# Cross-adapter image term moved to split float32r operands, with its staging and the third raw slot placed in the sum buffers

A Trainium2 kernel in raw Bass, reviewed for correctness before it was run.

## The reference

~~~python
import numpy as np
import jax
import jax.numpy as jnp
def _softmax(x, axis=-1):
    return jax.nn.softmax(x, axis=axis)
def _gelu(x):
    return jax.nn.gelu(x, approximate=True)
def _silu(x):
    return jax.nn.silu(x)
def _sigmoid(x):
    return jax.nn.sigmoid(x)
def _layernorm(x, axis=-1, eps=1e-05):
    m = jnp.mean(x, axis=axis, keepdims=True)
    v = jnp.var(x, axis=axis, keepdims=True)
    return (x - m) / jnp.sqrt(v + eps)
def _scatter_add(tgt, idx, src, axis=0):
    return tgt.at[idx].add(src)
def _segment_sum(src, seg, n):
    return jax.ops.segment_sum(src, seg, n)
kernel_name = 'mk_cond_resid_d2_seqx_r2_60581c'
def setup_inputs(seed: int=0):
    np.random.seed(seed)
    _w = jnp.asarray
    def _rec_inputs():
        import jax
        import jax.numpy as jnp
        _rk = jax.random.key(seed)
        x = -7.109e-05 + 0.9999 * jax.random.normal(jax.random.fold_in(_rk, 1), (8, 512, 2048), jnp.float32)
        _lenS = 512 - jax.random.randint(jax.random.fold_in(_rk, 7), (8,), 0, max(1, 512 // 4) + 1, jnp.int32)
        _lenS2 = 512 - jax.random.randint(jax.random.fold_in(_rk, 8), (8,), 0, max(1, 512 // 4) + 1, jnp.int32)
        itok_B_4_50 = jax.random.randint(jax.random.fold_in(_rk, 11), (8,), 4, 51, jnp.int32)
        itok_B_0_23 = jax.random.randint(jax.random.fold_in(_rk, 12), (8,), 0, 24, jnp.int32)
        return (x, itok_B_4_50, itok_B_0_23)
    x, itok_B_4_50, itok_B_0_23 = _rec_inputs()
    def _L0_cond_setup():
        import jax, jax.numpy as jnp
        import numpy as np
        RANK = 16
        ALPHA = 16.0
        SCALING = ALPHA / RANK
        key = jax.random.key(seed)
        k1, k2, k3, k4 = jax.random.split(key, 4)
        batch, n_tok, d_in, d_out, n_adapters, rank = (8, 1024, 2048, 2048, 64, RANK)
        x = jax.random.normal(k1, (batch, n_tok, d_in), dtype=jnp.float32)
        A = jax.random.normal(k2, (n_adapters, d_out, rank), dtype=jnp.float32) * 0.02
        B = jax.random.normal(k3, (n_adapters, rank, d_in), dtype=jnp.float32)
        adapter_ids = jax.random.randint(k4, (batch,), 0, n_adapters, dtype=jnp.int32)
        return {'x': x, 'A': A, 'B': B, 'adapter_ids': adapter_ids}
    _L0_cond_all = _L0_cond_setup()
    _L0_cond_in = {k: v for k, v in _L0_cond_all.items() if k in ('A', 'B')}
    del _L0_cond_all
    def _L1_cond_setup():
        import jax, jax.numpy as jnp
        import numpy as np
        R = 16
        ALPHA = 32
        SCALING = ALPHA / R
        SLOTS = 32
        IN_F = 2048
        OUT_F = 2048
        B, T = (8, 512)
        key = jax.random.key(seed)
        k1, k2, k3, k4, k5, k6 = jax.random.split(key, 6)
        x = jax.random.normal(k1, (B, T, IN_F), dtype=jnp.float32)
        adapter_mapping = jax.random.randint(k2, (B,), 0, SLOTS, dtype=jnp.int32)
        W = jax.random.normal(k3, (OUT_F, IN_F), dtype=jnp.float32) * 0.02
        b = jax.random.normal(k4, (OUT_F,), dtype=jnp.float32) * 0.02
        lora_As = jax.random.normal(k5, (SLOTS, IN_F, R), dtype=jnp.float32) * 0.02
        lora_Bs = jax.random.normal(k6, (SLOTS, R, OUT_F), dtype=jnp.float32) * 0.02
        return {'x': x, 'adapter_mapping': adapter_mapping, 'W': W, 'b': b, 'lora_As': lora_As, 'lora_Bs': lora_Bs}
    _L1_cond_all = _L1_cond_setup()
    _L1_cond_in = {k: v for k, v in _L1_cond_all.items() if k in ('W', 'b', 'lora_As', 'lora_Bs')}
    del _L1_cond_all
    return {'x': x, 'itok_B_4_50': itok_B_4_50, 'itok_B_0_23': itok_B_0_23, 'L0_cond_A': _L0_cond_in['A'], 'L0_cond_B': _L0_cond_in['B'], 'L1_cond_W': _L1_cond_in['W'], 'L1_cond_b': _L1_cond_in['b'], 'L1_cond_lora_As': _L1_cond_in['lora_As'], 'L1_cond_lora_Bs': _L1_cond_in['lora_Bs']}
def reference(x, itok_B_4_50, itok_B_0_23, L0_cond_A, L0_cond_B, L1_cond_W, L1_cond_b, L1_cond_lora_As, L1_cond_lora_Bs):
    import jax
    import jax.numpy as jnp
    def _L0_cond_ref(x, A, B, adapter_ids):
        import jax, jax.numpy as jnp
        import numpy as np
        RANK = 16
        ALPHA = 16.0
        SCALING = ALPHA / RANK
        B_req = B[adapter_ids]
        A_req = A[adapter_ids]
        Bx = jnp.einsum('bni,bri->bnr', x, B_req)
        out = jnp.einsum('bnr,bor->bno', Bx, A_req)
        return out * SCALING
    def _L1_cond_ref(x, adapter_mapping, W, b, lora_As, lora_Bs):
        import jax, jax.numpy as jnp
        import numpy as np
        R = 16
        ALPHA = 32
        SCALING = ALPHA / R
        SLOTS = 32
        IN_F = 2048
        OUT_F = 2048
        B, T = (8, 512)
        base_out = jnp.einsum('bti,oi->bto', x, W) + b
        A = lora_As[adapter_mapping]
        Bm = lora_Bs[adapter_mapping]
        lora_h = jnp.einsum('bti,bir->btr', x, A)
        lora_out = jnp.einsum('btr,bro->bto', lora_h, Bm)
        return base_out + lora_out * SCALING
    x = x + _L0_cond_ref(x, L0_cond_A, L0_cond_B, itok_B_4_50)
    x = x + _L1_cond_ref(x, itok_B_0_23, L1_cond_W, L1_cond_b, L1_cond_lora_As, L1_cond_lora_Bs)
    return x
_drawn_inputs = setup_inputs
def setup_inputs(seed=0):
    import zlib
    import numpy as np
    out = dict(_drawn_inputs(seed))
    spreads = {}
    factors = {'L1_cond_b': 8.0}
    for name, (base, spread) in spreads.items():
        noise = np.random.default_rng([zlib.crc32(name.encode()), seed]).standard_normal(out[name].shape)
        drawn = base * np.exp(spread * noise) if base else spread * noise
        out[name] = jnp.asarray(drawn.astype(out[name].dtype))
    for name, factor in factors.items():
        out[name] = (out[name] * factor).astype(out[name].dtype)
    return out
~~~

## The kernel before

This version passed the check below.

~~~python
from contextlib import ExitStack
import concourse.bass as bass
from concourse import mybir
F32 = mybir.dt.float32
F32R = mybir.dt.float32r
I32 = mybir.dt.int32
ALU = mybir.AluOpType
ACT = mybir.ActivationFunctionType
P = 128
NB = 8
T = 512
D = 2048
C = D // P
R = 16
SCALE1 = 32.0 / R
DMA = 16
GROUPS = NB // 2
PRODUCTS = 7
H = C // 2
CH = H // 2
PER_GROUP = PRODUCTS * H
STEPS = GROUPS * PER_GROUP
W_BLOCKS = [((1, 0), (0, 0)), ((0, 0), (1, 1)), ((0, 0), (0, 1)), ((0, 0), None),
            ((0, 1), (1, 1)), ((1, 1), None), ((1, 0), (1, 1))]
W_SIGN = [ALU.subtract, ALU.add, ALU.add, None, ALU.subtract, None, ALU.add]
W_IDENTITY = [-1.0, 2.0, 1.0, 1.0, -1.0, 1.0, 1.0]
COPIED = [0, 1, 4]
RELEASED = [1, 2, 3, 4, 5, 6]
SUMMED = [0, 1, 2, 4, 6]
KEPT_IN = {0: 1, 1: 1, 2: 1, 4: 1, 6: 1}
STAGED = [1, 2, 3, 5, 6]
STREAMED = [2, 3, 5, 6]
RANKED = [3, 4, 5, 6]
W_ONES, W_TWOS, W_PARTS = 3, 2, 2
X_PARTS = 6
BANKS = 4
X_LOAD_AT = (0, 1, 3, 5)
X_SUM_AT = (1, 3, 5, 6)
X_SPLIT_AT = (2, 4, 7, 7)
def split_at(p):
    return X_SPLIT_AT if p > 1 else (4, 5, 7, 7)
IMAGE = 32
def where(s):
    g, rest = divmod(s, PER_GROUP)
    return (g, *divmod(rest, H))
def turn(n):
    return 2 * (n // 2) + 1 - n % 2
def background(s):
    if s >= STEPS:
        return []
    g, i, o = where(s)
    if g:
        places = (0, 2, 4, 6)
        return [IMAGE + 16 * g + 4 * i + places.index(o)] if i < 4 and o in places else []
    if 4 <= s <= 16:
        counts = (2, 3, 2, 3, 2, 3, 2, 3, 2, 3, 2, 3, 2)
        first = sum(counts[:s - 4])
        return list(range(first, first + counts[s - 4]))
    if 19 <= s <= 22:
        return [IMAGE + 2 * (s - 19), IMAGE + 2 * (s - 19) + 1]
    return [IMAGE + 8 + s - 24] if 24 <= s <= 31 else []
def chunk(z):
    return (None, z) if z < IMAGE else (turn((z - IMAGE) // 8), (z - IMAGE) % 8)
def streamed(z):
    n, k = chunk(z)
    return n is None or (k < 4) == (n % 2 == 1)
STEP_OF = {z: s for s in range(STEPS) for z in background(s)}
STREAM = {z: y for y, z in enumerate(z for z in sorted(STEP_OF) if streamed(z))}
CHUNK_OF_STREAM = {y: z for z, y in STREAM.items()}
def raw_slot(y):
    return y % 3 if y < IMAGE else y % 2
def raw_loads(y):
    return sum(raw_slot(u) == raw_slot(y) for u in range(y + 1))
def raw_before(y):
    return max((u for u in range(y) if raw_slot(u) == raw_slot(y)), default=None)
FIRST = {STEP_OF[IMAGE + 8 * turn(n)]: n for n in range(NB)}
LAST = {STEP_OF[IMAGE + 8 * turn(n) + 7]: n for n in range(NB)}
IMAGE_LAST = {STEP_OF[8 * j + 7]: j for j in range(4)}
RANK_SPLIT = {(2, 7): 3, (4, 0): 4, (5, 0): 5, (6, 0): 6}
def has_sum(s):
    g, i, o = where(s)
    return s >= 0 and i in SUMMED and g <= KEPT_IN[i]
def is_made(s):
    return s >= 0 and (has_sum(s) or where(s)[1] not in SUMMED)
def made_before(s):
    return sum(is_made(t) for t in range(s))
def loads_of_one(s):
    return s // W_ONES + (s % W_ONES > 0)
def loads_of_two(k):
    return k // W_TWOS + (k % W_TWOS > 0)
def copied_before(s):
    return sum(where(t)[1] in COPIED for t in range(s))
def released_before(s):
    return sum(where(t)[1] in RELEASED for t in range(s))
def keeps_sum(s):
    return has_sum(s) and where(s)[0] == KEPT_IN[where(s)[1]]
def sums_before(s):
    return sum(has_sum(t) for t in range(s))
SUM_STEPS = [s for s in range(STEPS) if has_sum(s)]
def kept_in_slot(s):
    return sum(keeps_sum(t) for t in range(s % W_ONES, s + 1, W_ONES))
def rank_number(g, i):
    return len(RANKED) * g + RANKED.index(i)
def staged_number(p, r):
    g, i = divmod(p, PRODUCTS)
    return CH * (len(STAGED) * g + STAGED.index(i)) + r
def loads_in_slot(p, r):
    g, i = divmod(p, PRODUCTS)
    return 2 * (len(STREAMED) * g + STREAMED.index(i)) + r // 2
def last_staged(p, r):
    q = CH * p + r - 2
    while q // CH % PRODUCTS not in STAGED:
        q -= CH
    return q
def build(nc, x, ids0, ids1, a0_down, b0, w, w_rows, bias, a1, b1, identity, mask, w_sums, images, out):
    with ExitStack() as ctx:
        def sb(name, shape, dt, stack=ctx):
            return stack.enter_context(nc.sbuf_tensor(name, shape, dt))
        def bank(name):
            return ctx.enter_context(nc.psum_tensor(name, [P, T], F32))
        def sem(name):
            return ctx.enter_context(nc.semaphore(name))
        resident = [sb(f"resident{k}", [P, H, T], F32) for k in range(2)]
        x_stage = [sb(f"x_stage{k}", [P, 2, T], F32) for k in range(2)]
        w_one = [sb(f"w_one{k}", [P, H, P], F32) for k in range(W_ONES)]
        w_two = [sb(f"w_two{k}", [P, H, P], F32) for k in range(W_TWOS)]
        w_hi = [sb(f"w_hi{k}", [P, H, P], F32R) for k in range(W_PARTS)]
        w_lo = [sb(f"w_lo{k}", [P, H, P], F32R) for k in range(W_PARTS)]
        bg_raw = [sb(f"bg_raw{k}", [P, 2, T], F32) for k in range(2)]
        bg_hi = [sb(f"bg_hi{k}", [P, 2, T], F32R) for k in range(2)]
        bg_lo = [sb(f"bg_lo{k}", [P, 2, T], F32R) for k in range(2)]
        down_raw = [sb(f"down_raw{k}", [P, C, R], F32) for k in range(2)]
        sums = [sb(f"sums{k}", [P, H, T], F32) for k in range(3)]
        x_hi = [sb(f"x_hi{k}", [P, 2, T], F32R) for k in range(4)]
        x_lo = [sb(f"x_lo{k}", [P, 2, T], F32R) for k in range(4)]
        with ExitStack() as early:
            a1_raw = sb("a1_raw", [P, NB, C, R], F32, early)
            a0_raw = sb("a0_raw", [P, NB, C, R], F32, early)
            a0_hi = sb("a0_hi", [P, C, NB, R], F32R, early)
            a0_lo = sb("a0_lo", [P, C, NB, R], F32R, early)
            b1_rows = sb("b1_rows", [P, T], F32, early)
            image = sb("image", [P, T], F32, early)
            bg_raw.append(sb("bg_raw2", [P, 2, T], F32, early))
        for k in (4, 5):
            x_hi.append(sb(f"x_hi{k}", [P, 2, T], F32R))
            x_lo.append(sb(f"x_lo{k}", [P, 2, T], F32R))
        down = sb("down", [P, C, 4, 2, R], F32R)
        rank_raw = sb("rank_raw", [96, D // 2], F32)
        rank_w = sb("rank_w", [96, D // 2], F32R)
        rank_x = [sb(f"rank_x{k}", [96, T], F32R) for k in range(2)]
        rank_sum = sb("rank_sum", [2 * R, T], F32)
        sb("after_images", [P, 4 * P], F32)
        identity_sb = sb("identity_sb", [P, P], F32R)
        bias_sb = sb("bias_sb", [P, C], F32)
        ids_sb = sb("ids_sb", [1, 2, NB], I32)
        mask_sb = sums[1][:, 0, 0:P]
        across = sums[1][:, H - 1, T - P:T]
        a1_cols = sums[1][:, CH - 1:H - 1, :].rearrange("p o t -> p (o t)")
        acc = [bank(f"acc{k}") for k in range(BANKS)]
        down_ps = bank("down_ps")
        image_ps = [bank(f"image_ps{k}") for k in range(2)]
        ids_loaded = sem("ids_loaded")
        bias_loaded = sem("bias_loaded")
        a0_loaded = sem("a0_loaded")
        a1_loaded = sem("a1_loaded")
        mask_loaded = sem("mask_loaded")
        b1_rows_loaded = sem("b1_rows_loaded")
        identity_loaded = sem("identity_loaded")
        a1_ready = sem("a1_ready")
        across_done = sem("across_done")
        across_ready = sem("across_ready")
        a0_hi_ready = sem("a0_hi_ready")
        a0_ready = sem("a0_ready")
        b1_rows_used = sem("b1_rows_used")
        image_ready = sem("image_ready")
        image_stored = sem("image_stored")
        first_loaded = [sem(f"first_loaded{h}") for h in range(2)]
        first_summed = sem("first_summed")
        first_hi_ready = sem("first_hi_ready")
        first_ready = sem("first_ready")
        w_one_loaded = [sem(f"w_one_loaded{k}") for k in range(W_ONES)]
        w_two_loaded = [sem(f"w_two_loaded{k}") for k in range(W_TWOS)]
        w_summed = sem("w_summed")
        w_made = sem("w_made")
        w_kept = [sem(f"w_kept{k}") for k in range(W_ONES)]
        w_hi_ready = sem("w_hi_ready")
        w_ready = sem("w_ready")
        resident_loaded = [[sem(f"resident_loaded{k}_{r}") for r in range(CH)] for k in range(2)]
        x_loaded = [sem(f"x_loaded{k}") for k in range(2)]
        x_summed = sem("x_summed")
        x_hi_ready = sem("x_hi_ready")
        x_ready = sem("x_ready")
        x_used = sem("x_used")
        step_done = sem("step_done")
        copied = sem("copied")
        first_added = sem("first_added")
        bank_free = sem("bank_free")
        out_stored = [sem(f"out_stored{o}") for o in range(H)]
        bg_loaded = [sem(f"bg_loaded{k}") for k in range(3)]
        bg_hi_ready = sem("bg_hi_ready")
        bg_ready = sem("bg_ready")
        bg_used = sem("bg_used")
        down_loaded = sem("down_loaded")
        down_hi_ready = sem("down_hi_ready")
        down_ready = sem("down_ready")
        down_copied = sem("down_copied")
        down_added = sem("down_added")
        rank_x_hi_ready = sem("rank_x_hi_ready")
        rank_x_ready = sem("rank_x_ready")
        rank_loaded = sem("rank_loaded")
        rank_hi_ready = sem("rank_hi_ready")
        rank_ready = sem("rank_ready")
        rank_done = sem("rank_done")
        block = ctx.enter_context(nc.Block())
        def f32(ap):
            return ap.bitcast(F32)
        def x_chunk(n, k, r):
            return x[n][:, H * k + 2 * r:H * k + 2 * r + 2, :]
        def x_source(p, r):
            i = p % PRODUCTS
            if i in STAGED:
                return x_stage[r % 2][:, :, :]
            return resident[1 if i == 0 else 0][:, 2 * r:2 * r + 2, :]
        def bg_source(z):
            n, k = chunk(z)
            if streamed(z):
                return bg_raw[raw_slot(STREAM[z])][:, :, :]
            return resident[n % 2][:, 2 * (k % 4):2 * (k % 4) + 2, :]
        def rank_side(i):
            return (0 if i in (5, 6) else 1), (1 if i in (4, 5) else 0)
        @block.sync
        def _(sp):
            def load_w(s):
                g, i, o = where(s)
                one, two = W_BLOCKS[i]
                if s >= W_ONES:
                    sp.wait_ge(w_ready, s - W_ONES + 1)
                    if keeps_sum(s - W_ONES):
                        sp.wait_ge(w_kept[s % W_ONES], DMA * kept_in_slot(s - W_ONES))
                if two and not has_sum(s):
                    made = PER_GROUP * KEPT_IN[i] + s % PER_GROUP
                    sp.wait_ge(w_kept[made % W_ONES], DMA * kept_in_slot(made))
                    source = w_sums[SUMMED.index(i), o]
                else:
                    source = w[H * one[1] + o][:, H * one[0]:H * (one[0] + 1), :]
                sp.dma_start(w_one[s % W_ONES][:, :, :], source).then_inc(w_one_loaded[s % W_ONES], DMA)
                if has_sum(s):
                    k = sums_before(s)
                    if k >= W_TWOS:
                        sp.wait_ge(w_summed, k - W_TWOS + 1)
                    sp.dma_start(w_two[k % W_TWOS][:, :, :], w[H * two[1] + o][:, H * two[0]:H * (two[0] + 1), :])\
                      .then_inc(w_two_loaded[k % W_TWOS], DMA)
            def keep_sum(s):
                if keeps_sum(s):
                    sp.wait_ge(w_made, made_before(s) + 1)
                    sp.dma_start(w_sums[SUMMED.index(where(s)[1]), where(s)[2]], w_one[s % W_ONES][:, :, :])\
                      .then_inc(w_kept[s % W_ONES], DMA)
            def load_resident(g, k, r):
                if g:
                    sp.wait_ge(x_summed, staged_number(PRODUCTS * (g - 1) + 5 + k, r) + 1)
                sp.dma_start(resident[k][:, 2 * r:2 * r + 2, :], x_chunk(2 * g + k, k, r))\
                  .then_inc(resident_loaded[k][r], DMA)
            def load_x(p, r):
                g, i = divmod(p, PRODUCTS)
                if i not in STREAMED:
                    return
                sp.wait_ge(x_ready, last_staged(p, r) + 1)
                source = x_chunk(2 * g + 1, 0, r) if i < 4 else x_chunk(2 * g, 1, r)
                sp.dma_start(x_stage[r % 2][:, :, :], source).then_inc(x_loaded[r % 2], DMA)
            def load_bg(z):
                if not streamed(z):
                    return
                y = STREAM[z]
                if raw_before(y) is not None:
                    sp.wait_ge(bg_ready, CHUNK_OF_STREAM[raw_before(y)] + 1)
                n, k = chunk(z)
                source = w_rows[k // 8][:, 2 * (k % 8):2 * (k % 8) + 2, :] if n is None \
                    else x_chunk(n, 1 - n % 2, k % 4)
                k = raw_slot(y)
                sp.dma_start(bg_raw[k][:, :, :], source).then_inc(bg_loaded[k], DMA)
            def store(s):
                g, i, o = where(s)
                if i not in RANKED:
                    return
                side, half = rank_side(i)
                k = rank_number(g, i)
                sp.wait_ge(bank_free, released_before(s) + 1)
                if k:
                    sp.wait_ge(out_stored[o], DMA * k)
                sp.dma_start(out[C * (2 * g + side) + H * half + o], sums[(2, 1, 2, 0)[i - 3]][:, o, :])\
                  .then_inc(out_stored[o], DMA)
            def adapter(n, table):
                a = sp.value_load(ids_sb[0:1, 1, n:n + 1], min_val=0, max_val=table.shape[0] - 1)
                return table[bass.ds(a, 1)]
            for h in range(2):
                half = slice(CH * h, CH * (h + 1))
                for tile, (k, q) in zip((w_one[0], w_two[0]), W_BLOCKS[0]):
                    sp.dma_start(tile[:, half, :], w[H * q][:, H * k:H * (k + 1), :][:, half, :])\
                      .then_inc(first_loaded[h], DMA)
                load_resident(0, 1, h)
            for r in (2, 3):
                load_resident(0, 1, r)
            load_w(1)
            load_w(2)
            for r in range(2):
                load_resident(0, 0, r)
            for s in range(STEPS):
                g, i, o = where(s)
                p = PRODUCTS * g + i
                keep_sum(s + 1)
                if o in X_LOAD_AT and p + 1 < PRODUCTS * GROUPS:
                    load_x(p + 1, X_LOAD_AT.index(o))
                if s + W_ONES < STEPS:
                    load_w(s + W_ONES)
                if s == 0:
                    for r in (2, 3):
                        load_resident(0, 0, r)
                    sp.wait_ge(ids_loaded, 2 * DMA)
                if s in (0, 1):
                    for n in range(4 * s, 4 * s + 4):
                        sp.dma_start(a1_raw[:, n, :, :], adapter(n, a1).rearrange("u p c r -> (u p) c r"))\
                          .then_inc(a1_loaded, DMA)
                if s == 3:
                    sp.dma_start(mask_sb, mask).then_inc(mask_loaded, DMA)
                    sp.dma_start(bias_sb[:, :], bias).then_inc(bias_loaded, DMA)
                if g + 1 < GROUPS and i == 5 and o < CH:
                    load_resident(g + 1, 0, o)
                if g + 1 < GROUPS and i == 6 and o < 2:
                    load_resident(g + 1, 1, 2 * o)
                    load_resident(g + 1, 1, 2 * o + 1)
                if s >= 2:
                    store(s - 2)
                for z in background(s + 2):
                    if s + 2 < PER_GROUP:
                        load_bg(z)
                for z in background(s + 3):
                    if s + 3 >= PER_GROUP:
                        load_bg(z)
            for s in (STEPS - 2, STEPS - 1):
                store(s)
            for o in range(H):
                sp.wait_ge(out_stored[o], DMA * 4 * GROUPS)
        @block.gpsimd
        def _(pool):
            def adapter(layer, n, table):
                a = pool.value_load(ids_sb[0:1, layer, n:n + 1], min_val=0, max_val=table.shape[0] - 1)
                return table[bass.ds(a, 1)]
            def load_down(n):
                if turn(n):
                    pool.wait_ge(down_ready, turn(n))
                pool.dma_start(down_raw[0][:, :, :], adapter(0, n, b0).rearrange("u p c r -> (u p) c r"))\
                    .then_inc(down_loaded, DMA)
                pool.dma_start(down_raw[1][:, :, :], adapter(1, n, a1).rearrange("u p c r -> (u p) c r"))\
                    .then_inc(down_loaded, DMA)
            def load_rank(g, i):
                side, half = rank_side(i)
                n, cols = 2 * g + side, slice(D // 2 * half, D // 2 * (half + 1))
                if rank_number(g, i):
                    pool.wait_ge(rank_ready, rank_number(g, i))
                pool.wait_ge(image_stored, DMA * 4)
                up = adapter(1, n, b1).rearrange("u r d -> (u r) d")[:, cols]
                for row in range(0, 96, 2 * R):
                    pool.dma_start(rank_raw[row:row + R, :], images[R * n:R * (n + 1), cols])\
                        .then_inc(rank_loaded, DMA)
                    pool.dma_start(rank_raw[row + R:row + 2 * R, :], up).then_inc(rank_loaded, DMA)
            def load_rows(j):
                cols = slice(T * j, T * (j + 1))
                if j:
                    pool.wait_ge(b1_rows_used, j)
                for n in range(NB):
                    pool.dma_start(b1_rows[R * n:R * (n + 1), :], adapter(1, n, b1).rearrange("u r d -> (u r) d")[:, cols])\
                        .then_inc(b1_rows_loaded, DMA)
            def keep_image(j):
                pool.wait_ge(image_ready, j + 1)
                pool.dma_start(images[:, T * j:T * (j + 1)], image[:, :]).then_inc(image_stored, DMA)
            pool.dma_start(identity_sb[:, :], identity).then_inc(identity_loaded, DMA)
            pool.dma_start(ids_sb[:, 0, :], ids0).then_inc(ids_loaded, DMA)
            pool.dma_start(ids_sb[:, 1, :], ids1).then_inc(ids_loaded, DMA)
            pool.wait_ge(ids_loaded, 2 * DMA)
            for n in range(NB):
                pool.dma_start(a0_raw[:, n, :, :], adapter(0, n, a0_down).rearrange("u p c r -> (u p) c r"))\
                    .then_inc(a0_loaded, DMA)
            for j in range(4):
                load_rows(j)
                if j:
                    keep_image(j - 1)
            for s in range(STEPS):
                g, i, o = where(s)
                if s + 4 in FIRST:
                    load_down(FIRST[s + 4])
                if s - 1 in IMAGE_LAST and IMAGE_LAST[s - 1] == 3:
                    keep_image(3)
                if i + 1 in RANKED and o == 3:
                    load_rank(g, i + 1)
        @block.tensor
        def _(pe):
            def multiply_chunk(z):
                pe.wait_ge(bg_ready, z + 1)
                n, k = chunk(z)
                hi, lo = bg_hi[z % 2], bg_lo[z % 2]
                if n is None:
                    j, k = divmod(k, 8)
                    ps = image_ps[j % 2]
                    if k == 0 and j >= 2:
                        pe.wait_ge(image_ready, j - 1)
                    if z == 0:
                        pe.wait_ge(a0_ready, 1)
                    for u in range(2):
                        c = 2 * k + u
                        wa = [t[:, c, :, :].rearrange("p n r -> p (n r)") for t in (a0_hi, a0_lo)]
                        pe.matmul(ps[:, :], wa[0], hi[:, u, :], start=(c == 0), stop=False)
                        pe.matmul(ps[:, :], wa[1], hi[:, u, :], start=False, stop=False)
                        if c // BANKS == j:
                            part = ps[:, P * (c % BANKS):P * (c % BANKS + 1)]
                            pe.matmul(part, wa[0], identity_sb[:, :], start=False, stop=False)
                            pe.matmul(part, wa[1], identity_sb[:, :], start=False, stop=False)
                        mm = pe.matmul(ps[:, :], wa[0], lo[:, u, :], start=False, stop=(c == C - 1))
                    mm.then_inc(bg_used, 1)
                    if k == (4 if j else 6):
                        pe.wait_ge(across_ready, 1)
                        pe.wait_ge(b1_rows_loaded, NB * DMA * (j + 1))
                        pe.matmul(ps[:, :], across, b1_rows[:, :], start=False, stop=False).then_inc(b1_rows_used, 1)
                    return
                if k == 0:
                    pe.wait_ge(down_ready, turn(n) + 1)
                    if turn(n):
                        pe.wait_ge(down_added, turn(n))
                for u in range(2):
                    c = 2 * k + u
                    weights = down[:, c, :, :, :].rearrange("p h l r -> p (h l r)")
                    pe.matmul(down_ps[:, :], weights, hi[:, u, :], start=(c == 0), stop=False)
                    mm = pe.matmul(down_ps[:, :], weights, lo[:, u, :], start=False, stop=(c == C - 1))
                mm.then_inc(bg_used, 1)
            def add_rank(s):
                g, i, o = where(s)
                if i not in RANKED:
                    return
                side, half = rank_side(i)
                if o == 0:
                    pe.wait_ge(rank_ready, rank_number(g, i) + 1)
                    pe.wait_ge(rank_x_ready, turn(2 * g + side) + 1)
                if i == 4:
                    pe.wait_ge(copied, copied_before(s) + 1)
                elif i != 6:
                    pe.wait_ge(first_added, 16 * g + 8 * (i // 5) + o + 1)
                pe.matmul(acc[s % BANKS][:, :], rank_w[:, P * o:P * (o + 1)], rank_x[side][:, :],
                          start=False, stop=True, skip_group_check=True).then_inc(rank_done, 1)
            def step(s):
                g, i, o = where(s)
                p = PRODUCTS * g + i
                ps, ws = acc[s % BANKS], s % W_PARTS
                zs = background(s)
                if s >= BANKS:
                    before = where(s - BANKS)[1]
                    if before in (0, 1):
                        pe.wait_ge(copied, copied_before(s - BANKS) + 1)
                    elif before in RELEASED:
                        pe.wait_ge(bank_free, released_before(s - BANKS) + 1)
                if s:
                    pe.wait_ge(w_ready, s + 1)
                else:
                    pe.wait_ge(first_ready, 1)
                for c in range(H):
                    if s == 0 and c == CH:
                        pe.wait_ge(w_ready, 1)
                    q = CH * p + c // 2
                    if o == 0 and c % 2 == 0:
                        pe.wait_ge(x_ready, q + 1)
                    hi, lo = x_hi[q % X_PARTS][:, c % 2, :], x_lo[q % X_PARTS][:, c % 2, :]
                    pe.matmul(ps[:, :], w_hi[ws][:, c, :], hi, start=(c == 0), stop=False)
                    pe.matmul(ps[:, :], w_hi[ws][:, c, :], lo, start=False, stop=False)
                    mm = pe.matmul(ps[:, :], w_lo[ws][:, c, :], hi, start=False, stop=(c == H - 1))
                    if o == H - 1 and c in (1, 3):
                        mm.then_inc(x_used, 1)
                    if c == H - 1:
                        mm.then_inc(step_done, 1)
                    if c == 1 and len(zs) > 0:
                        multiply_chunk(zs[0])
                    if c == 3 and s >= 1:
                        add_rank(s - 1)
                    if c == 5 and len(zs) > 1:
                        multiply_chunk(zs[1])
                    if c == 6 and len(zs) > 2:
                        multiply_chunk(zs[2])
            for s in range(5):
                step(s)
            pe.wait_ge(a0_loaded, NB * DMA)
            pe.wait_ge(a1_ready, 1)
            for c in range(C):
                mm = pe.matmul(down_ps[:, 0:P], a1_cols[:, P * c:P * (c + 1)], a0_raw[:, :, c, :], start=(c == 0), stop=(c == C - 1))
            mm.then_inc(across_done, 1)
            for s in range(5, STEPS):
                step(s)
            add_rank(STEPS - 1)
        @block.scalar
        def _(act):
            def split_w(s):
                g, i, o = where(s)
                if is_made(s):
                    act.wait_ge(w_made, made_before(s) + 1)
                else:
                    act.wait_ge(w_one_loaded[s % W_ONES], DMA * loads_of_one(s))
                if s >= W_PARTS:
                    act.wait_ge(step_done, s - W_PARTS + 1)
                act.activation(w_hi[s % W_PARTS][:, :, :], w_one[s % W_ONES][:, :, :], ACT.Copy).then_inc(w_hi_ready, 1)
            def split_x(p, r):
                i, q = p % PRODUCTS, CH * p + r
                if i in STAGED:
                    act.wait_ge(x_summed, staged_number(p, r) + 1)
                else:
                    act.wait_ge(resident_loaded[1 if i == 0 else 0][r], DMA * (p // PRODUCTS + 1))
                if q >= X_PARTS:
                    before, part = divmod(q - X_PARTS, CH)
                    if part < 2:
                        act.wait_ge(x_used, 2 * before + part + 1)
                    else:
                        act.wait_ge(step_done, H * (before + 1))
                if q == 4:
                    act.wait_ge(a1_ready, 1)
                if q == 5:
                    act.wait_ge(across_done, 1)
                    act.wait_ge(a0_ready, 1)
                act.activation(x_hi[q % X_PARTS][:, :, :], x_source(p, r), ACT.Copy).then_inc(x_hi_ready, 1)
            def copy(s):
                g, i, o = where(s)
                if i not in COPIED:
                    return
                if i == 1:
                    act.wait_ge(bank_free, released_before(s) + 1)
                else:
                    act.wait_ge(step_done, s + 1)
                stored = 4 * g + (-1, -2, None, None, 1)[i]
                if stored > 0:
                    act.wait_ge(out_stored[o], DMA * stored)
                act.activation(sums[1 if i == 1 else 2][:, o, :], acc[s % BANKS][:, :], ACT.Copy).then_inc(copied, 1)
            def split_bg(z):
                n, k = chunk(z)
                if streamed(z):
                    y = STREAM[z]
                    act.wait_ge(bg_loaded[raw_slot(y)], DMA * raw_loads(y))
                else:
                    act.wait_ge(resident_loaded[n % 2][k % 4], DMA * (n // 2 + 1))
                if z >= 2:
                    act.wait_ge(bg_used, z - 1)
                act.activation(bg_hi[z % 2][:, :, :], bg_source(z), ACT.Copy).then_inc(bg_hi_ready, 1)
            def split_down(n):
                act.wait_ge(down_loaded, 2 * DMA * (turn(n) + 1))
                if turn(n):
                    act.wait_ge(down_added, turn(n))
                else:
                    act.wait_ge(bg_used, IMAGE)
                act.activation(down[:, :, 0, 0, :], down_raw[0][:, :, :], ACT.Copy)
                act.activation(down[:, :, 0, 1, :], down_raw[1][:, :, :], ACT.Copy, scale=SCALE1).then_inc(down_hi_ready, 1)
            def copy_down(n):
                act.wait_ge(bg_used, IMAGE + 8 * (turn(n) + 1))
                if turn(n) == 0:
                    act.wait_ge(image_stored, 4 * DMA)
                else:
                    act.wait_ge(rank_x_ready, turn(n))
                act.activation(rank_sum[:, :], down_ps[2 * R:4 * R, :], ACT.Copy).then_inc(down_copied, 1)
            def split_rank_x(n):
                act.wait_ge(down_added, turn(n) + 1)
                if n >= 2:
                    act.wait_ge(rank_done, 32 * (n // 2) - (0 if n % 2 == 0 else 16))
                act.activation(rank_x[n % 2][0:2 * R, :], rank_sum[:, :], ACT.Copy)
                act.activation(rank_x[n % 2][2 * R:4 * R, :], rank_sum[:, :], ACT.Copy).then_inc(rank_x_hi_ready, 1)
            def split_rank(g, i):
                m = rank_number(g, i)
                act.wait_ge(rank_loaded, 6 * DMA * (m + 1))
                if m:
                    act.wait_ge(rank_done, H * m)
                act.activation(rank_w[:, :], rank_raw[:, :], ACT.Copy).then_inc(rank_hi_ready, 1)
            act.wait_ge(w_made, 1)
            act.activation(w_hi[0][:, 0:CH, :], w_one[0][:, 0:CH, :], ACT.Copy).then_inc(first_hi_ready, 1)
            split_x(0, 0)
            act.wait_ge(w_summed, 1)
            act.activation(w_hi[0][:, CH:H, :], w_one[0][:, CH:H, :], ACT.Copy).then_inc(w_hi_ready, 1)
            for r in range(1, CH):
                split_x(0, r)
            split_w(1)
            for s in range(STEPS):
                g, i, o = where(s)
                p = PRODUCTS * g + i
                if s >= 1 and where(s - 1)[1] != 1:
                    copy(s - 1)
                if 1 <= s < STEPS - 1:
                    split_w(s + 1)
                if s >= 1 and where(s - 1)[1] == 1:
                    copy(s - 1)
                if s == 2:
                    act.wait_ge(a0_loaded, NB * DMA)
                    act.activation(a0_hi[:, :, :, :], a0_raw[:, :, :, :].rearrange("p n c r -> p c n r"), ACT.Copy)\
                       .then_inc(a0_hi_ready, 1)
                if s == 3:
                    act.wait_ge(a1_loaded, NB * DMA)
                    act.activation(a1_cols.rearrange("p (c n r) -> p c n r", c=C, n=NB),
                                   a1_raw[:, :, :, :].rearrange("p n c r -> p c n r"), ACT.Copy).then_inc(a1_ready, 1)
                if o in split_at(p + 1)[:2] and p + 1 < PRODUCTS * GROUPS:
                    split_x(p + 1, split_at(p + 1).index(o))
                if s - 1 in LAST:
                    copy_down(LAST[s - 1])
                if s + 1 in FIRST:
                    split_down(FIRST[s + 1])
                if s:
                    for z in background(s + 1):
                        split_bg(z)
                if s - 1 in LAST:
                    split_rank_x(LAST[s - 1])
                if (i, o) in RANK_SPLIT:
                    split_rank(g, RANK_SPLIT[i, o])
                if o == X_SPLIT_AT[2] and p + 1 < PRODUCTS * GROUPS:
                    split_x(p + 1, 2)
                    split_x(p + 1, 3)
        @block.vector
        def _(dve):
            def make_w(s):
                if s >= STEPS or not is_made(s):
                    return
                g, i, o = where(s)
                one = w_one[s % W_ONES]
                dve.wait_ge(w_one_loaded[s % W_ONES], DMA * loads_of_one(s))
                if has_sum(s):
                    k = sums_before(s)
                    dve.wait_ge(w_two_loaded[k % W_TWOS], DMA * loads_of_two(k))
                    dve.tensor_tensor(one[:, :, :], one[:, :, :], w_two[k % W_TWOS][:, :, :], W_SIGN[i])\
                       .then_inc(w_summed, 1)
                    dve.wait_ge(w_summed, k + 1)
                dve.scalar_tensor_tensor(out=one[:, o, :], in0=f32(identity_sb[:, :]), scalar=W_IDENTITY[i],
                                         in1=one[:, o, :], op0=ALU.mult, op1=ALU.add).then_inc(w_made, 1)
            def split_w(s):
                dve.wait_ge(w_hi_ready, s + 1)
                dve.tensor_tensor(w_lo[s % W_PARTS][:, :, :], w_one[s % W_ONES][:, :, :],
                                  f32(w_hi[s % W_PARTS][:, :, :]), ALU.subtract).then_inc(w_ready, 1)
            def sum_x(p, r):
                g, i = divmod(p, PRODUCTS)
                if i not in STAGED:
                    return
                stage, cs = x_stage[r % 2][:, :, :], slice(2 * r, 2 * r + 2)
                if i == 1:
                    for k in range(2):
                        dve.wait_ge(resident_loaded[k][r], DMA * (g + 1))
                    if last_staged(p, r) >= 0:
                        dve.wait_ge(x_ready, last_staged(p, r) + 1)
                    dve.tensor_tensor(stage, resident[0][:, cs, :], resident[1][:, cs, :], ALU.add).then_inc(x_summed, 1)
                    return
                dve.wait_ge(x_loaded[r % 2], DMA * (loads_in_slot(p, r) + 1))
                dve.tensor_tensor(stage, stage, resident[1 if i in (3, 6) else 0][:, cs, :],
                                  ALU.subtract if i in (2, 6) else ALU.add).then_inc(x_summed, 1)
            def split_x(p, r):
                q = CH * p + r
                dve.wait_ge(x_hi_ready, q + 1)
                dve.tensor_tensor(x_lo[q % X_PARTS][:, :, :], x_source(p, r),
                                  f32(x_hi[q % X_PARTS][:, :, :]), ALU.subtract).then_inc(x_ready, 1)
            def split_bg(z):
                dve.wait_ge(bg_hi_ready, z + 1)
                dve.tensor_tensor(bg_lo[z % 2][:, :, :], bg_source(z), f32(bg_hi[z % 2][:, :, :]), ALU.subtract)\
                   .then_inc(bg_ready, 1)
            def add(s):
                g, i, o = where(s)
                ps = acc[s % BANKS][:, :]
                a0, b1, mid = (t[:, o, :] for t in sums)
                if i in (1, 2, 3, 5):
                    dve.wait_ge(step_done, s + 1)
                if i == 1:
                    dve.wait_ge(copied, copied_before(s - H) + 1)
                    if g:
                        dve.wait_ge(out_stored[o], DMA * 4 * g)
                    dve.tensor_tensor(a0, mid, ps, ALU.add).then_inc(bank_free, 1)
                if i == 2:
                    dve.wait_ge(copied, copied_before(s - H) + 1)
                    dve.tensor_tensor(b1, b1, ps, ALU.add).then_inc(bank_free, 1)
                if i == 3:
                    dve.tensor_tensor(b1, b1, ps, ALU.subtract).then_inc(first_added, 1)
                if i == 5:
                    dve.wait_ge(copied, copied_before(s - H) + 1)
                    dve.tensor_tensor(a0, a0, ps, ALU.subtract).then_inc(first_added, 1)
            def complete(s):
                g, i, o = where(s)
                if i not in RANKED:
                    return
                tile, f = sums[(2, 1, 2, 0)[i - 3]][:, o, :], H * rank_side(i)[1] + o
                if rank_number(g, i) == 0 and o == 0:
                    dve.wait_ge(bias_loaded, DMA)
                dve.wait_ge(rank_done, H * rank_number(g, i) + o + 1)
                dve.scalar_tensor_tensor(out=tile, in0=acc[s % BANKS][:, :], scalar=bias_sb[:, f:f + 1], in1=tile,
                                         op0=ALU.add, op1=ALU.add).then_inc(bank_free, 1)
            def split_down(n):
                dve.wait_ge(down_hi_ready, turn(n) + 1)
                dve.tensor_tensor(down[:, :, 1, 0, :], down_raw[0][:, :, :], f32(down[:, :, 0, 0, :]), ALU.subtract)
                dve.scalar_tensor_tensor(out=down[:, :, 1, 1, :], in0=down_raw[1][:, :, :], scalar=SCALE1,
                                         in1=f32(down[:, :, 0, 1, :]), op0=ALU.mult, op1=ALU.subtract)\
                   .then_inc(down_ready, 1)
            def add_down(n):
                dve.wait_ge(down_copied, turn(n) + 1)
                dve.tensor_tensor(rank_sum[:, :], down_ps[0:2 * R, :], rank_sum[:, :], ALU.add).then_inc(down_added, 1)
            def split_rank_x(n):
                dve.wait_ge(rank_x_hi_ready, turn(n) + 1)
                dve.tensor_tensor(rank_x[n % 2][4 * R:6 * R, :], rank_sum[:, :], f32(rank_x[n % 2][0:2 * R, :]),
                                  ALU.subtract).then_inc(rank_x_ready, 1)
            def split_rank(g, i):
                dve.wait_ge(rank_hi_ready, rank_number(g, i) + 1)
                lo = rank_w[2 * R:4 * R, :]
                dve.tensor_tensor(lo, rank_raw[2 * R:4 * R, :], f32(lo), ALU.subtract).then_inc(rank_ready, 1)
            def sum_half(h):
                half = slice(CH * h, CH * (h + 1))
                dve.wait_ge(first_loaded[h], 2 * DMA)
                dve.tensor_tensor(w_one[0][:, half, :], w_one[0][:, half, :], w_two[0][:, half, :], W_SIGN[0])\
                   .then_inc(w_summed if h else first_summed, 1)
            def split_half(h):
                half = slice(CH * h, CH * (h + 1))
                if h:
                    dve.wait_ge(w_hi_ready, 1)
                else:
                    dve.wait_ge(first_hi_ready, 1)
                dve.tensor_tensor(w_lo[0][:, half, :], w_one[0][:, half, :], f32(w_hi[0][:, half, :]), ALU.subtract)\
                   .then_inc(w_ready if h else first_ready, 1)
            sum_half(0)
            dve.wait_ge(first_summed, 1)
            dve.wait_ge(identity_loaded, DMA)
            dve.scalar_tensor_tensor(out=w_one[0][:, 0, :], in0=f32(identity_sb[:, :]), scalar=W_IDENTITY[0],
                                     in1=w_one[0][:, 0, :], op0=ALU.mult, op1=ALU.add).then_inc(w_made, 1)
            split_half(0)
            sum_half(1)
            split_x(0, 0)
            split_half(1)
            for r in range(1, CH):
                split_x(0, r)
            make_w(1)
            split_w(1)
            make_w(2)
            for s in range(STEPS):
                g, i, o = where(s)
                p = PRODUCTS * g + i
                if o == 0 and s:
                    split_x(p, 3)
                if s >= 1:
                    add(s - 1)
                if 1 <= s < STEPS - 1:
                    split_w(s + 1)
                if p + 1 < PRODUCTS * GROUPS:
                    if o in X_SUM_AT:
                        sum_x(p + 1, X_SUM_AT.index(o))
                    if o in split_at(p + 1)[:2]:
                        split_x(p + 1, split_at(p + 1).index(o))
                if s - 1 in LAST:
                    add_down(LAST[s - 1])
                if s + 1 in FIRST:
                    split_down(FIRST[s + 1])
                if s:
                    make_w(s + 2)
                    for z in background(s + 1):
                        split_bg(z)
                if s == 2:
                    dve.wait_ge(a0_hi_ready, 1)
                    dve.tensor_tensor(a0_lo[:, :, :, :], a0_raw[:, :, :, :].rearrange("p n c r -> p c n r"),
                                      f32(a0_hi[:, :, :, :]), ALU.subtract).then_inc(a0_ready, 1)
                if s >= 1:
                    complete(s - 1)
                if s == 5:
                    dve.wait_ge(across_done, 1)
                    dve.wait_ge(mask_loaded, DMA)
                    dve.tensor_tensor(across, down_ps[:, 0:P], mask_sb, ALU.mult).then_inc(across_ready, 1)
                if s - 1 in IMAGE_LAST:
                    j = IMAGE_LAST[s - 1]
                    dve.wait_ge(bg_used, 8 * (j + 1))
                    if j:
                        dve.wait_ge(image_stored, DMA * j)
                    dve.tensor_copy(image[:, :], image_ps[j % 2][:, :]).then_inc(image_ready, 1)
                    if j == 3:
                        dve.memset(f32(down[:, :, 2:4, :, :]), 0.0)
                if s - 1 in LAST:
                    split_rank_x(LAST[s - 1])
                if (i, o) in RANK_SPLIT:
                    split_rank(g, RANK_SPLIT[i, o])
                if o == X_SPLIT_AT[2] and p + 1 < PRODUCTS * GROUPS:
                    split_x(p + 1, 2)
            add(STEPS - 1)
            complete(STEPS - 1)
def kernel(x, itok_B_4_50, itok_B_0_23, L0_cond_A, L0_cond_B, L1_cond_W, L1_cond_b,
           L1_cond_lora_As, L1_cond_lora_Bs):
    import numpy as np
    import concourse.bacc as bacc
    from concourse.bass_utils import run_bass_kernel_spmd
    def laid(a, shape, order):
        return np.ascontiguousarray(np.asarray(a).reshape(shape).transpose(order))
    n0, n1 = L0_cond_A.shape[0], L1_cond_lora_As.shape[0]
    arrays = {
        "x": laid(x, (NB, T, C, P), (0, 3, 2, 1)),
        "ids0": laid(itok_B_4_50, (1, NB), (0, 1)),
        "ids1": laid(itok_B_0_23, (1, NB), (0, 1)),
        "a0_down": laid(L0_cond_A, (n0, C, P, R), (0, 2, 1, 3)),
        "b0": laid(L0_cond_B, (n0, R, C, P), (0, 3, 2, 1)),
        "w": laid(L1_cond_W, (C, P, C, P), (0, 3, 2, 1)),
        "w_rows": laid(L1_cond_W, (D // T, T, C, P), (0, 3, 2, 1)),
        "bias": laid(L1_cond_b, (C, P), (1, 0)),
        "a1": laid(L1_cond_lora_As, (n1, C, P, R), (0, 2, 1, 3)),
        "b1": laid(L1_cond_lora_Bs, (n1, R, D), (0, 1, 2)),
        "identity": np.eye(P, dtype=np.float32),
        "mask": np.kron(np.eye(NB), np.full((R, R), SCALE1)).astype(np.float32),
    }
    nc = bacc.Bacc("TRN2", target_bir_lowering=False, num_devices=1, dynamic_dma_scratch_size=1024)
    aps = [nc.dram_tensor(name, a.shape, mybir.dt.from_np(a.dtype), kind="ExternalInput").ap()
           for name, a in arrays.items()]
    w_sums = nc.dram_tensor("w_sums", (len(SUMMED), H, P, H, P), F32, kind="Internal").ap()
    images = nc.dram_tensor("images", (P, D), F32, kind="Internal").ap()
    out = nc.dram_tensor("out", (NB * C, P, T), F32, kind="ExternalOutput").ap()
    build(nc, *aps, w_sums, images, out)
    got = run_bass_kernel_spmd(nc, [arrays], core_ids=[0]).results[0]["out"]
    return np.ascontiguousarray(got.reshape(NB, C, P, T).transpose(0, 3, 1, 2)).reshape(NB, T, D)
~~~

## The change

The image term that combines the masked adapter cross product with the second adapter's rows was a single fp32 matmul per column block. It now runs as three float32r matmuls on high and low parts: `across_hi`, `across_lo`, `rows_hi` and `rows_lo`, the same split the rest of the kernel uses. The raw rows, the unsplit `across` and the third `bg_raw` slot move into parts of `sums[0]` and `sums[1]` that are not needed before product 1. That leaves room for the split copies in the early region at an unchanged footprint. ScalarE makes the high part of each row block and VectorE the low part, at the steps in `ROWS_SPLIT_AT`.

~~~diff
--- before.py
+++ after.py
@@ -39,8 +39,9 @@
 X_SPLIT_AT = (2, 4, 7, 7)
 def split_at(p):
     return X_SPLIT_AT if p > 1 else (4, 5, 7, 7)
 IMAGE = 32
+ROWS_SPLIT_AT = (6, 8, 11, 14)
 def where(s):
     g, rest = divmod(s, PER_GROUP)
     return (g, *divmod(rest, H))
 def turn(n):
@@ -137,11 +138,12 @@
             a1_raw = sb("a1_raw", [P, NB, C, R], F32, early)
             a0_raw = sb("a0_raw", [P, NB, C, R], F32, early)
             a0_hi = sb("a0_hi", [P, C, NB, R], F32R, early)
             a0_lo = sb("a0_lo", [P, C, NB, R], F32R, early)
-            b1_rows = sb("b1_rows", [P, T], F32, early)
+            across_hi, across_lo = (sb(f"across_{k}", [P, P], F32R, early) for k in ("hi", "lo"))
+            sb("before_image", [P, 2 * P], F32, early)
             image = sb("image", [P, T], F32, early)
-            bg_raw.append(sb("bg_raw2", [P, 2, T], F32, early))
+            rows_hi, rows_lo = (sb(f"rows_{k}", [P, T], F32R, early) for k in ("hi", "lo"))
         for k in (4, 5):
             x_hi.append(sb(f"x_hi{k}", [P, 2, T], F32R))
             x_lo.append(sb(f"x_lo{k}", [P, 2, T], F32R))
         down = sb("down", [P, C, 4, 2, R], F32R)
@@ -153,9 +155,11 @@
         identity_sb = sb("identity_sb", [P, P], F32R)
         bias_sb = sb("bias_sb", [P, C], F32)
         ids_sb = sb("ids_sb", [1, 2, NB], I32)
         mask_sb = sums[1][:, 0, 0:P]
-        across = sums[1][:, H - 1, T - P:T]
+        across = sums[1][:, 1, 0:P]
+        b1_rows = sums[1][:, H - 1, :]
+        bg_raw.append(sums[0][:, H - 2:H, :])
         a1_cols = sums[1][:, CH - 1:H - 1, :].rearrange("p o t -> p (o t)")
         acc = [bank(f"acc{k}") for k in range(BANKS)]
         down_ps = bank("down_ps")
         image_ps = [bank(f"image_ps{k}") for k in range(2)]
@@ -167,11 +171,15 @@
         b1_rows_loaded = sem("b1_rows_loaded")
         identity_loaded = sem("identity_loaded")
         a1_ready = sem("a1_ready")
         across_done = sem("across_done")
+        across_made = sem("across_made")
         across_ready = sem("across_ready")
         a0_hi_ready = sem("a0_hi_ready")
         a0_ready = sem("a0_ready")
+        across_hi_ready = sem("across_hi_ready")
+        rows_hi_ready = sem("rows_hi_ready")
+        rows_ready = sem("rows_ready")
         b1_rows_used = sem("b1_rows_used")
         image_ready = sem("image_ready")
         image_stored = sem("image_stored")
         first_loaded = [sem(f"first_loaded{h}") for h in range(2)]
@@ -365,9 +373,9 @@
                     pool.dma_start(rank_raw[row + R:row + 2 * R, :], up).then_inc(rank_loaded, DMA)
             def load_rows(j):
                 cols = slice(T * j, T * (j + 1))
                 if j:
-                    pool.wait_ge(b1_rows_used, j)
+                    pool.wait_ge(rows_ready, j)
                 for n in range(NB):
                     pool.dma_start(b1_rows[R * n:R * (n + 1), :], adapter(1, n, b1).rearrange("u r d -> (u r) d")[:, cols])\
                         .then_inc(b1_rows_loaded, DMA)
             def keep_image(j):
@@ -417,10 +425,13 @@
                         mm = pe.matmul(ps[:, :], wa[0], lo[:, u, :], start=False, stop=(c == C - 1))
                     mm.then_inc(bg_used, 1)
                     if k == (4 if j else 6):
                         pe.wait_ge(across_ready, 1)
-                        pe.wait_ge(b1_rows_loaded, NB * DMA * (j + 1))
-                        pe.matmul(ps[:, :], across, b1_rows[:, :], start=False, stop=False).then_inc(b1_rows_used, 1)
+                        pe.wait_ge(rows_ready, j + 1)
+                        hi, lo = across_hi[:, :], across_lo[:, :]
+                        pe.matmul(ps[:, :], hi, rows_hi[:, :], start=False, stop=False)
+                        pe.matmul(ps[:, :], lo, rows_hi[:, :], start=False, stop=False)
+                        pe.matmul(ps[:, :], hi, rows_lo[:, :], start=False, stop=False).then_inc(b1_rows_used, 1)
                     return
                 if k == 0:
                     pe.wait_ge(down_ready, turn(n) + 1)
                     if turn(n):
@@ -603,8 +614,14 @@
                     split_down(FIRST[s + 1])
                 if s:
                     for z in background(s + 1):
                         split_bg(z)
+                if s in ROWS_SPLIT_AT:
+                    j = ROWS_SPLIT_AT.index(s)
+                    act.wait_ge(b1_rows_loaded, NB * DMA * (j + 1))
+                    if j:
+                        act.wait_ge(b1_rows_used, j)
+                    act.activation(rows_hi[:, :], b1_rows, ACT.Copy).then_inc(rows_hi_ready, 1)
                 if s - 1 in LAST:
                     split_rank_x(LAST[s - 1])
                 if (i, o) in RANK_SPLIT:
                     split_rank(g, RANK_SPLIT[i, o])
@@ -758,9 +775,17 @@
                     complete(s - 1)
                 if s == 5:
                     dve.wait_ge(across_done, 1)
                     dve.wait_ge(mask_loaded, DMA)
-                    dve.tensor_tensor(across, down_ps[:, 0:P], mask_sb, ALU.mult).then_inc(across_ready, 1)
+                    dve.tensor_tensor(across, down_ps[:, 0:P], mask_sb, ALU.mult).then_inc(across_made, 1)
+                    dve.wait_ge(across_made, 1)
+                    dve.tensor_copy(across_hi[:, :], across).then_inc(across_hi_ready, 1)
+                    dve.wait_ge(across_hi_ready, 1)
+                    dve.tensor_tensor(across_lo[:, :], across, f32(across_hi[:, :]), ALU.subtract).then_inc(across_ready, 1)
+                if s in ROWS_SPLIT_AT:
+                    j = ROWS_SPLIT_AT.index(s)
+                    dve.wait_ge(rows_hi_ready, j + 1)
+                    dve.tensor_tensor(rows_lo[:, :], b1_rows, f32(rows_hi[:, :]), ALU.subtract).then_inc(rows_ready, 1)
                 if s - 1 in IMAGE_LAST:
                     j = IMAGE_LAST[s - 1]
                     dve.wait_ge(bg_used, 8 * (j + 1))
                     if j:
~~~

## The check

The check is the build for the chip, then a run in the instruction-level simulator with its race detector on. The run must end, and the outputs must be finite and agree with the reference within bounds. The ways it can end:

A. it passes
B. a data race: two accesses to the same memory (SBUF, PSUM or DRAM) that nothing orders, a PSUM bank conflict among them
C. a semaphore race: a wait that different increments can meet, or an increment or clear that is not ordered with a wait and can change what the wait sees
D. deadlock or hang: instructions wait on each other for ever, whether the build finds the cycle, the simulator stops, or the run times out
E. NaN or inf turns up in an output or on the way
F. wrong values: finite, but they differ from the reference by more than the check allows
G. a read of memory that was never written or still holds another tile's data, or an access out of bounds
H. the build refuses the kernel: no space, an operand or instruction that the hardware rules do not allow, or a check of the builder such as low-precision accumulation
I. the chip stops the program with an error

## The review, before the run

**Order of waits around the row split (least trust).** For the rows, PE used to need only a DMA here. It now runs `pe.wait_ge(rows_ready, j + 1)` inside `multiply_chunk`, so PE depends on ACT and DVE at that point. Both make the rows late in their step, after `for z in background(s + 1): split_bg(z)`.

The chunks per step, from `counts`, are:
- step 5: 2, 3, 4
- step 6: 5, 6
- step 7: 7, 8, 9
- step 9: 12, 13, 14
- step 12: 20, 21
- step 15: 27, 28, 29

ACT's `split_bg(z)` waits `bg_used >= z - 1`, that is, until chunk z-2 has been multiplied.

Block j = 0:
- `k == (4 if j else 6)` selects chunk 6, which PE multiplies in step 6 at c == 5. PE increments `bg_used` to 7, then blocks on `rows_ready >= 1`.
- `ROWS_SPLIT_AT[0]` is 6. ACT iteration 6 first does `split_bg` of 7, 8 and 9.
- Chunk 7 needs `bg_used >= 6` and chunk 8 needs 7, and both pass. Chunk 9 needs 8, which is chunk 7, and chunk 7 sits in PE step 7.
- PE is still in step 6, so ACT never reaches the `rows_hi` activation.
- DVE iteration 6 blocks in `split_bg(9)` on `bg_hi_ready >= 10`, ahead of its own `rows_lo` subtract.

The cycle is PE on `rows_ready`, DVE on `bg_hi_ready`, ACT on `bg_used`, and back to PE. No other instruction increments these semaphores, and each engine's stream is in order, so nothing breaks it.

The other blocks are safe:
- j = 1: rows at s = 8 follow `split_bg(14)`, which needs `bg_used >= 13`. Chunk 12 increments that before PE's wait.
- j = 2: `split_bg(21)` needs 20, and PE waits after chunk 20.
- j = 3: `split_bg(29)` needs 28, and PE waits after chunk 28.

These three split one step before the use. Only j = 0 splits in the step that uses it.

**Pool.** `load_rows(j)` waits `rows_ready >= j`. `keep_image` follows in an order that DVE's iterations 8, 11 and 14 satisfy, because rows come before image there. No extra cycle.

**Early layout.** `across_hi`, `across_lo` and `before_image` take 512 + 512 + 1024 bytes, which is the span of `rank_x[0]`. `image` still lies under `rank_x[1]`, `rows_hi` under `rank_sum` and `rows_lo` under `after_images`. The total stays 40960 bytes per partition, so there is no space problem. Later writers come after `image_stored` reaches 4 * DMA.

**`b1_rows` in `sums[1][:, H - 1, :]`.** `a1_cols` ends at row 6, so they are disjoint. ACT's `copy(15)` waits `bank_free` from DVE `add(15)`, after the last row read at s = 14. Safe.

**`across` in `sums[1][:, 1, 0:P]`.** It is used only at s = 5. `copy(9)` comes later, behind `bank_free`. The read-after-write pairs on DVE are covered by `across_made` and `across_hi_ready`.

**`bg_raw[2]` in `sums[0][:, 6:8, :]`.** The last stream in slot 2 is 29, read by DVE in iteration 14. `add(14)` writes row 6 in iteration 15 on the same engine, with no explicit wait for that write after read. The kernel guards the similar `x_stage` case with a wait on its own semaphore, so a strict detector might object. Those steps lie beyond the stall.

**`rows_hi` and `rows_lo` reuse.** ACT waits `b1_rows_used >= j` before rewriting `rows_hi`. DVE is ordered behind it by `rows_hi_ready`. Safe.

**Dtypes and numerics.** All matmul operands in the new term are float32r, written by compute engines with the rounding idiom used elsewhere. hi·hi + lo·hi + hi·lo drops only lo·lo. All three land between the `start` and `stop` of the same bank, on columns already written. Safe.

Chances: A 4, B 3, C 1, D 89, E 0.5, F 0.5, G 0.5, H 1, I 0.5.
Forecast: D.

## The result

The version deadlocked.

~~~text
DeadlockException: Deadlock detected!
simulate(): machine quiescent with 29 timeline(s) still parked — deadlock:
  core 0 I-11529: parked on SemWait { wait: SyncWait { sync_type: semaphore, id: 165, ant_name: Some("bg_hi_ready"), wait_mode: sem_ge_imm, wait_value: Some(10), wait_reg: None }, receive_overhead_ns: 7 }
  core 0 I-11531: parked on DeviceAcquire { device: Engine { engine: DVE, component: WAIT_STAGE }, role: OTHER, parts: DeviceParts { mask: 65535, mode: 0 } }
  core 0 I-11533: parked on DeviceAcquire { device: Engine { engine: DVE, component: WAIT_STAGE }, role: OTHER, parts: DeviceParts { mask: 65535, mode: 0 } }
  core 0 I-11535: parked on DeviceAcquire { device: Engine { engine: DVE, component: WAIT_STAGE }, role: OTHER, parts: DeviceParts { mask: 65535, mode: 0 } }
  core 0 I-1897: parked on SemWait { wait: SyncWait { sync_type: semaphore, id: 115, ant_name: Some("rows_ready"), wait_mode: sem_ge_imm, wait_value: Some(1), wait_reg: None }, receive_overhead_ns: 8 }
  core 0 I-238: parked on SemWait { wait: SyncWait { sync_type: semaphore, id: 166, ant_name: Some("bg_ready"), wait_mode: sem_ge_imm, wait_value: Some(10), wait_reg: None }, receive_overhead_ns: 0 }
  core 0 I-3129: parked on DeviceAcquire { device: Engine { engine: PE, component: WAIT_STAGE }, role: OTHER, parts: DeviceParts { mask: 65535, mode: 0 } }
  core 0 I-3129: parked on SemWait { wait: SyncWait { sync_type: semaphore, id: 115, ant_name: Some("rows_ready"), wait_mode: sem_ge_imm, wait_value: Some(1), wait_reg: None }, receive_overhead_ns: 29 }
  core 0 I-3130: parked on DeviceAcquire { device: Engine { engine: PE, component: WAIT_STAGE }, role: OTHER, parts: DeviceParts { mask: 65535, mode: 0 } }
  core 0 I-3131: parked on DeviceAcquire { device: Engine { engine: PE, component: WAIT_STAGE }, role: OTHER, parts: DeviceParts { mask: 65535, mode: 0 } }
  core 0 I-3132: parked on DeviceAcquire { device: Engine { engine: PE, component: WAIT_STAGE }, role: OTHER, parts: DeviceParts { mask: 65535, mode: 0 } }
  core 0 I-3133: parked on DeviceAcquire { device: Engine { engine: PE, component: WAIT_STAGE }, role: OTHER, parts: DeviceParts { mask: 65535, mode: 0 } }
  core 0 I-3134: parked on DeviceAcquire { device: Engine { engine: PE, component: WAIT_STAGE }, role: OTHER, parts: DeviceParts { mask: 65535, mode: 0 } }
  core 0 I-3135: parked on DeviceAcquire { device: Engine { engine: PE, component: WAIT_STAGE }, role: OTHER, parts: DeviceParts { mask: 65535, mode: 0 } }
[cut]
~~~

## The repair

A later version passed the same check. Against the failing version:

~~~diff
--- before.py
+++ after.py
@@ -40,7 +40,7 @@
 def split_at(p):
     return X_SPLIT_AT if p > 1 else (4, 5, 7, 7)
 IMAGE = 32
-ROWS_SPLIT_AT = (6, 8, 11, 14)
+ROWS_SPLIT_AT = (5, 8, 11, 14)
 def where(s):
     g, rest = divmod(s, PER_GROUP)
     return (g, *divmod(rest, H))
@@ -682,6 +682,8 @@
                     dve.wait_ge(copied, copied_before(s - H) + 1)
                     if g:
                         dve.wait_ge(out_stored[o], DMA * 4 * g)
+                    elif o == H - 2:
+                        dve.wait_ge(bg_ready, IMAGE - 2)
                     dve.tensor_tensor(a0, mid, ps, ALU.add).then_inc(bank_free, 1)
                 if i == 2:
                     dve.wait_ge(copied, copied_before(s - H) + 1)
~~~

## Which parts matter

Each of these was run through the same check:

- only the part of the repair at lines 43 to 43 (from `ROWS_SPLIT_AT = (6, 8, 11, 14)`) of the failing version: failed with a data race ("RaceCondition: Single-core race (core 0) / WRITE(sums0) without proper synchronization with prior op READ(sums0) which is DVE instruction #115, but this WRITE is only synchronized with DVE instructions through #113. / Prior Instruction I-11670 : DVE TensorTensor wait:S[bg_hi_ready]>=30 out=[dt.float32r@bg_lo1_set:[[1024, 128], [1, 1024]]] in=[dt.float32@sums0_set+3072:[[4096, 128], [1, 1024]], dt.float32@bg_hi1_set:[[1024, 128], [1, 1024]]] op=AluOpType.subtract  update:S[bg_ready]++1")
- only the part of the repair at lines 685 to 685 (from `dve.tensor_tensor(a0, mid, ps, ALU.add).then_inc(bank_free, 1)`) of the failing version: deadlocked, as before

## Why

Chunks are spread over steps by `counts`, starting at step 4: step 4 takes 0 and 1, step 5 takes 2, 3, 4, step 6 takes 5, 6, and step 7 takes 7, 8, 9. For block j = 0, the new row matmuls follow chunk 6, because `if k == (4 if j else 6):`. Chunk 6 is the second chunk of step 6.

Code order on each engine:

- **PE.** In step 6, chunk 6 increments `bg_used` to 7. PE then stands at `pe.wait_ge(rows_ready, j + 1)`, which asks for 1. Chunk 7 comes later, in step 7.
- **ACT.** In iteration 6, `for z in background(s + 1):` splits chunks 7, 8 and 9. Only after that loop comes `if s in ROWS_SPLIT_AT:`, which makes `rows_hi`. Chunk z waits through `act.wait_ge(bg_used, z - 1)`, so 7 needs 6, 8 needs 7 and 9 needs 8. The eighth increment is chunk 7's, which lies behind PE's wait.
- **DVE.** In iteration 6, it splits chunks 7, 8 and 9 before its own row split. For chunk 9 it waits for `bg_hi_ready` of 10, which ACT has not raised. The increment of `rows_ready` is behind that wait.

So PE waits for DVE, DVE for ACT and ACT for PE. The message shows DVE on `bg_hi_ready` 10 and two waiters on `rows_ready` 1. Only PE and Pool wait on `rows_ready`, so the second is Pool's `load_rows(1)`. The waiter on `bg_ready` 10 fits SP reloading the raw slot of chunk 9. Pool and SP are held up but are not in the cycle. ACT's own entry is not in the printed part and follows from the code.

`ROWS_SPLIT_AT = (5, 8, 11, 14)` removes the cycle. In iteration 5, ACT splits chunks 5 and 6, which need `bg_used` of 4 and 5. Chunk 4, in step 5, brings the fifth increment, and PE meets no row wait before chunk 6. ACT and DVE can therefore reach the row split without PE passing its row wait. The other three entries already lay one step before their use, in steps 9, 12 and 15.

The other hunk does not touch the deadlock: alone, it deadlocked as before. It cures a second fault that the deadlock hid. With only line 43 changed, the check reported a write of `sums0` racing with a read by a DVE subtract that waited `bg_hi_ready` of 30. That read is the split of chunk 29, the last in raw slot 2, and `+3072` is row 6 of 512 elements. The write is `add(14)`, where g = 0, i = 1 and o = 6, made in iteration 15 on the same engine.

The orders that reach `add(14)` stop short. ACT's split of chunk 29 needs `bg_used` of 28, hence chunk 27's matmul, hence the DVE split of chunk 27. Chunks 28 and 29 are not covered, which fits the tool's #113 against #115 if the three splits are numbered in a row; that numbering is an inference.

`dve.wait_ge(bg_ready, IMAGE - 2)` waits for the increment of chunk 29's own split, which stands earlier in the same stream. It orders the write and cannot block for ever. It also covers row 7, which `add(15)` writes later.

Both hunks are needed: each alone failed. The evidence does not settle whether the unordered write would have overtaken the read outside the detector.

## On a chip

The deadlock would hang a chip too: the code's waits form a cycle over in-order queues, and the Trainium skill's "Debugging Trainium Hangs" names an unsatisfiable set of semaphore waits as a cause of kernel hangs. For the second fault, a same-engine write after read, nothing shown measures whether it does harm on a chip.

## The review in hindsight

The review was right, and named the cycle; the printed part of the message shows its DVE and PE waits. The deciding step was laying the chunks out per step and comparing the two positions: "Chunk 9 needs 8, which is chunk 7, and chunk 7 sits in PE step 7." With PE held after chunk 6 in step 6, that closed the loop. It also predicted the DVE wait exactly, `bg_hi_ready >= 10`. Checking the other three blocks isolated the one bad entry, the one the repair changes: "Only j = 0 splits in the step that uses it."

It also pointed to the second fault, the write of row 6 by `add(14)` after the read of chunk 29 "with no explicit wait for that write after read", and compared it with the guarded `x_stage` case. It hedged there with "a strict detector might object". Tracing which DVE instructions the waits before `add(14)` cover would have settled that nothing orders it behind the split of chunk 29. Placing it beyond the stall was correct, since the deadlock came first.

## What to carry to other kernels

When a wait on a DMA becomes a wait on work by other engines, place the new producers in each engine's code order, and check what those engines must pass first. If the producer sits behind a lookahead loop that needs the waiter's later steps, the engines lock up, so give every entry of a schedule table its own count. When a buffer is moved onto memory that another phase writes, find the last reader on each engine and a wait that covers it, even on the writer's own engine. A first failure can hide a second one, so trace past it.
